# Rebalancing the first two blocks of a fused LM block: weight-split slots, scale computation, PV bank assignment and query-stack ownership

A Trainium2 kernel in raw Bass, reviewed for correctness before it was run.

## The reference

~~~python
import numpy as np
import jax
import jax.numpy as jnp
def _softmax(x, axis=-1):
    return jax.nn.softmax(x, axis=axis)
def _gelu(x):
    return jax.nn.gelu(x, approximate=True)
def _silu(x):
    return jax.nn.silu(x)
def _sigmoid(x):
    return jax.nn.sigmoid(x)
def _layernorm(x, axis=-1, eps=1e-05):
    m = jnp.mean(x, axis=axis, keepdims=True)
    v = jnp.var(x, axis=axis, keepdims=True)
    return (x - m) / jnp.sqrt(v + eps)
def _scatter_add(tgt, idx, src, axis=0):
    return tgt.at[idx].add(src)
def _segment_sum(src, seg, n):
    return jax.ops.segment_sum(src, seg, n)
kernel_name = 'mk_lm_tower_d1_tok_ids2048_r4_0e961c'
def setup_inputs(seed: int=0):
    np.random.seed(seed)
    _w = jnp.asarray
    def _rec_inputs():
        import jax
        import jax.numpy as jnp
        _rk = jax.random.key(seed)
        x = jax.random.randint(jax.random.fold_in(_rk, 1), (2, 1024), 0, 128, jnp.int32)
        return x
    x = _rec_inputs()
    def _L0_tok_setup():
        import jax, jax.numpy as jnp
        import numpy as np
        VOCAB = 128
        D_VIS = 512
        D_TXT = 512
        EPS = 1e-06
        VOCAB_OFFSET = 0
        def rms_norm(x, weight, eps):
            xf = x.astype(jnp.float32)
            var = jnp.mean(xf * xf, axis=-1, keepdims=True)
            normed = xf * jax.lax.rsqrt(var + eps)
            if weight is not None:
                normed = normed * weight.astype(jnp.float32)
            return normed.astype(x.dtype)
        key = jax.random.key(seed)
        k_ids, k_emb, k_w, k_proj = jax.random.split(key, 4)
        input_ids = jax.random.randint(k_ids, (8, 1024), 0, VOCAB, dtype=jnp.int64)
        emb_table = jax.random.normal(k_emb, (VOCAB, D_VIS), dtype=jnp.float32) * 0.02
        norm_weight = jnp.ones((D_VIS,), dtype=jnp.float32) + 0.01 * jax.random.normal(k_w, (D_VIS,), dtype=jnp.float32)
        proj_weight = jax.random.normal(k_proj, (D_TXT, D_VIS), dtype=jnp.float32) * 0.02
        return {'input_ids': input_ids, 'emb_table': emb_table, 'norm_weight': norm_weight, 'proj_weight': proj_weight}
    _L0_tok_all = _L0_tok_setup()
    _L0_tok_in = {k: v for k, v in _L0_tok_all.items() if k in ('emb_table', 'norm_weight', 'proj_weight')}
    del _L0_tok_all
    def _L0_attn_setup():
        import math
        import jax, jax.numpy as jnp
        import numpy as np
        B, T, D = (2, 512, 512)
        NH, NKV = (32, 8)
        HD = D // NH
        key = jax.random.key(seed)
        kx, kq, kk, kv, ko = jax.random.split(key, 5)
        s = 1.0 / math.sqrt(D)
        return {'x': jax.random.normal(kx, (B, T, D), dtype=jnp.float32), 'wq': jax.random.normal(kq, (D, NH * HD), dtype=jnp.float32) * s, 'wk': jax.random.normal(kk, (D, NKV * HD), dtype=jnp.float32) * s, 'wv': jax.random.normal(kv, (D, NKV * HD), dtype=jnp.float32) * s, 'wo': jax.random.normal(ko, (NH * HD, D), dtype=jnp.float32) * s}
    _L0_attn_all = _L0_attn_setup()
    _L0_attn_in = {k: v for k, v in _L0_attn_all.items() if k in ('wq', 'wk', 'wv', 'wo')}
    del _L0_attn_all
    def _L0_ffn_setup():
        import jax, jax.numpy as jnp
        import numpy as np
        DIM_IN = 512
        DIM_HIDDEN = 2048
        key = jax.random.key(seed)
        k_x, k_g, k_u, k_d = jax.random.split(key, 4)
        s_in = 1.0 / np.sqrt(DIM_IN)
        s_hid = 1.0 / np.sqrt(DIM_HIDDEN)
        x = jax.random.normal(k_x, (4, 512, DIM_IN), dtype=jnp.float32)
        w_gate = jax.random.uniform(k_g, (DIM_HIDDEN, DIM_IN), jnp.float32, -s_in, s_in)
        w_up = jax.random.uniform(k_u, (DIM_HIDDEN, DIM_IN), jnp.float32, -s_in, s_in)
        w_down = jax.random.uniform(k_d, (DIM_IN, DIM_HIDDEN), jnp.float32, -s_hid, s_hid)
        return {'x': x, 'w_gate': w_gate, 'w_up': w_up, 'w_down': w_down}
    _L0_ffn_all = _L0_ffn_setup()
    _L0_ffn_in = {k: v for k, v in _L0_ffn_all.items() if k in ('w_gate', 'w_up', 'w_down')}
    del _L0_ffn_all
    return {'x': x, 'L0_tok_emb_table': _L0_tok_in['emb_table'], 'L0_tok_norm_weight': _L0_tok_in['norm_weight'], 'L0_tok_proj_weight': _L0_tok_in['proj_weight'], 'L0_attn_wq': _L0_attn_in['wq'], 'L0_attn_wk': _L0_attn_in['wk'], 'L0_attn_wv': _L0_attn_in['wv'], 'L0_attn_wo': _L0_attn_in['wo'], 'L0_ffn_w_gate': _L0_ffn_in['w_gate'], 'L0_ffn_w_up': _L0_ffn_in['w_up'], 'L0_ffn_w_down': _L0_ffn_in['w_down']}
def reference(x, L0_tok_emb_table, L0_tok_norm_weight, L0_tok_proj_weight, L0_attn_wq, L0_attn_wk, L0_attn_wv, L0_attn_wo, L0_ffn_w_gate, L0_ffn_w_up, L0_ffn_w_down):
    import jax
    import jax.numpy as jnp
    def _L0_tok_ref(input_ids, emb_table, norm_weight, proj_weight):
        import jax, jax.numpy as jnp
        import numpy as np
        VOCAB = 128
        D_VIS = 512
        D_TXT = 512
        EPS = 1e-06
        VOCAB_OFFSET = 0
        def rms_norm(x, weight, eps):
            xf = x.astype(jnp.float32)
            var = jnp.mean(xf * xf, axis=-1, keepdims=True)
            normed = xf * jax.lax.rsqrt(var + eps)
            if weight is not None:
                normed = normed * weight.astype(jnp.float32)
            return normed.astype(x.dtype)
        hard_emb = emb_table[input_ids - VOCAB_OFFSET]
        hard_emb_norm = rms_norm(hard_emb, norm_weight, EPS)
        proj = jnp.einsum('bsd,ed->bse', hard_emb_norm, proj_weight)
        return rms_norm(proj, None, EPS)
    def _L0_attn_ref(x, wq, wk, wv, wo):
        import math
        import jax, jax.numpy as jnp
        import numpy as np
        B, T, D = (2, 512, 512)
        NH, NKV = (32, 8)
        HD = D // NH
        bsz, seqlen, _ = x.shape
        q = (x @ wq).reshape(bsz, seqlen, NH, HD).transpose(0, 2, 1, 3)
        k = (x @ wk).reshape(bsz, seqlen, NKV, HD).transpose(0, 2, 1, 3)
        v = (x @ wv).reshape(bsz, seqlen, NKV, HD).transpose(0, 2, 1, 3)
        rep = NH // NKV
        k = jnp.repeat(k, rep, axis=1)
        v = jnp.repeat(v, rep, axis=1)
        att = jnp.einsum('bhqd,bhkd->bhqk', q.astype(jnp.float32), k.astype(jnp.float32)) / math.sqrt(HD)
        mask = jnp.triu(jnp.ones((seqlen, seqlen), dtype=bool), k=1)
        att = jnp.where(mask[None, None, :, :], -jnp.inf, att)
        att = jax.nn.softmax(att, axis=-1)
        y = jnp.einsum('bhqk,bhkd->bhqd', att, v.astype(jnp.float32)).astype(q.dtype)
        y = y.transpose(0, 2, 1, 3).reshape(bsz, seqlen, NH * HD)
        return y @ wo
    def _L0_ffn_ref(x, w_gate, w_up, w_down):
        import jax, jax.numpy as jnp
        import numpy as np
        DIM_IN = 512
        DIM_HIDDEN = 2048
        gate = jnp.einsum('bsd,hd->bsh', x, w_gate)
        up = jnp.einsum('bsd,hd->bsh', x, w_up)
        gated = jax.nn.silu(gate) * up
        return jnp.einsum('bsh,dh->bsd', gated, w_down)
    h = _L0_tok_ref(x, L0_tok_emb_table, L0_tok_norm_weight, L0_tok_proj_weight)
    h = h + _L0_attn_ref(_layernorm(h, axis=-1), L0_attn_wq, L0_attn_wk, L0_attn_wv, L0_attn_wo)
    h = h + _L0_ffn_ref(_layernorm(h, axis=-1), L0_ffn_w_gate, L0_ffn_w_up, L0_ffn_w_down)
    return h
_drawn_inputs = setup_inputs
def setup_inputs(seed=0):
    import zlib
    import numpy as np
    out = dict(_drawn_inputs(seed))
    spreads = {}
    factors = {}
    for name, (base, spread) in spreads.items():
        noise = np.random.default_rng([zlib.crc32(name.encode()), seed]).standard_normal(out[name].shape)
        drawn = base * np.exp(spread * noise) if base else spread * noise
        out[name] = jnp.asarray(drawn.astype(out[name].dtype))
    for name, factor in factors.items():
        out[name] = (out[name] * factor).astype(out[name].dtype)
    return out
~~~

## The kernel before

This version passed the check below.

Parts that the change does not touch are left out, as marked.

~~~python
import concourse.bass as bass
from concourse import mybir
from contextlib import ExitStack
ALU = mybir.AluOpType
ACT = mybir.ActivationFunctionType
AX = mybir.AxisListType
F32 = mybir.dt.float32
F16 = mybir.dt.float16
BF16 = mybir.dt.bfloat16
I32 = mybir.dt.int32
U32 = mybir.dt.uint32
P = 128
B, SEQ, VOCAB, D = 2, 1024, 128, 512
HEADS, KV, HD = 32, 8, 16
HID = 2048
TOK = B * SEQ
DC = D // P
HC = HID // P
TILES = TOK // P
BLK = 256
TPB = BLK // P
BLOCKS = TOK // BLK
REP = HEADS // KV
UPT = KV
UPB = UPT * TPB
GW = REP * P
PVW = 2 * HD + 1
SLOTS = HC + 4 * TPB
CH = 1024
NCH = 24
SHIFT = 3 * CH
STK = 64
MROW = 48
RING = 3
VFW = HD + 1
HALF_PAIRS = (9, 11, 12, 13, 14, 15)
TAIL_PAIRS = (9,)
DVE_STACK = UPB + 6
EARLY = 8
EPS_RMS, EPS_LN = 1e-6, 1e-5
NEG = -3.0e38
X_UP = 2.0 ** 11
C_UP = 32.0
QKV_UP = 512.0
ONE_K = 2.0 ** 14
SEEN_MAX = 1.5
TINY = 1e-30
FIRST_SLOTS = dict(yt=(11, 18), wo=(13, 19), h1=(16, 20), ln=(17, 20), rs=(19, 20), xhat=(19, 20), xn=(20, 21), xl=(21, 21), fetch=(17, 20), m=(22, 3))
SECOND_SLOTS = dict(yt=(15, 20), wo=(16, 21), h1=(17, 21), ln=(17, 21), rs=(17, 21), xhat=(17, 21), xn=(19, 23), xl=(19, 23), fetch=(18, 22), m=(22, 3))
LATER_SLOTS = dict(yt=(13, 20), wo=(14, 21), h1=(15, 21), ln=(15, 21), rs=(16, 21), xhat=(16, 21), xn=(18, 23), xl=(18, 23), fetch=(18, 22), m=(22, 3))
HI_FIRST = {3: 0, 6: 1, 8: 2, 10: 3, 13: 4, 17: 5, 21: 6, 22: 7}
LOW_FIRST = {4: (0,), 7: (1,), 9: (2,), 11: (3,), 13: (4,), 21: (5,), 22: (6,), 23: (7,)}
HI_NEXT = dict(zip((0, 1, 3, 5, 7, 8, 10, 11, 13, 14, 15, 16, 17, 18, 19, 20), range(EARLY, NCH)))
FILL = {14: 2, 15: 2, 20: 8, 21: 5}
SECOND_MAX_SLOT = 4
WARM = 8
COUNT_ORDER = (0, 2, 1, 3)
WO_SCALE_SLOT = 0
WO_HIGH_SLOTS = (1, 2)
LEAD_FILL = 10
GU_FILL = {0: 16, 1: 14, 2: 10, 3: 9, **{s: 1 for s in range(4, 12)}}
GU_GRAM = {s: (32 + 8 * s, 40 + 8 * s) for s in range(4, 12)}
GU_DIAG_SLOT, GU_SUM_SLOT = 12, 13
WO_LOW_SLOTS = (5, 10)
GROUP_SLOTS = range(3, 6)
GRAM = {17: (0, 18), 18: (18, 34), 19: (34, 64)}
DN_BOUND_SLOT, DN_SUM_SLOT, DN_MAX_SLOT, DN_SCALE_SLOT = 20, 21, 22, 3
GU_SCALE_SLOT = 13
PIECES = ((0, 5), (5, 10), (10, 14), (14, 16))
RSQRT_MAGIC = float(0x5F3759DF - (1 << 22) - (1 << 31))
NEWTON = 3
def lm_block(nc, x_col, embT, emb, nw, projT, wqkv, wo, ffn_w, out, tok_tab, l_tab0, l_tab1, g_tab0, g_tab1):
    ctx = ExitStack()
    with ctx:
        def sb(name, width, dt):
            return ctx.enter_context(nc.sbuf_tensor(name, [P, width], dt))
        def sem(name):
            return ctx.enter_context(nc.semaphore(name))
        wbuf = sb("ffn_weights", 2 * NCH * CH + SHIFT, F16)
        gated = sb("gated_split", 2 * HC * BLK, F16)
        gth, gtl = (gated[:, i * HC * BLK:(i + 1) * HC * BLK].rearrange("p (j n) -> p j n", j=HC) for i in (0, 1))
# ... lines 82 to 84 left out
        xTh, xTl = ([act[:, b * 2048 + i * 1024:b * 2048 + (i + 1) * 1024].rearrange("p (c n) -> p c n", c=DC)
                     for b in (0, 1)] for i in (0, 1))
        h1 = [act[:, 4096 + i * 1024:4096 + (i + 1) * 1024].bitcast(F32) for i in range(4)]
        QG = [sb(f"token_rows{i}", 3072, F16) for i in range(TPB)]
        h0g = [QG[k][:, 2048:3072].bitcast(F32) for k in range(TPB)]
        Qst = sb("q_stack", RING * 256, F16)
        E = [sb(f"weights{i}", GW, F32) for i in range(RING)]
        WT = sb("weights_split", 2 * RING * GW, F16)
# ... lines 93 to 119 left out
        def half(i, h):
            return wbuf[:, i * 2 * CH + h * CH:i * 2 * CH + (h + 1) * CH]
        def gu_w(j, up, c, h):
            return half(j, h)[:, up * 512 + c * P:up * 512 + (c + 1) * P]
        def dn_w(j, h):
# ... lines 125 to 177 left out
        ps = ctx.enter_context(nc.psum_tensor("banks", [P, 8 * 512], F32))
# ... lines 179 to 184 left out
        def wo_bank(t):
            return b_S[0] if t == 1 else tail(t)
        def pv_bank(pair):
            if pair in TAIL_PAIRS:
                return b_tail
            return f_bank[1] if pair < UPB // 2 and pair % 2 == 1 else b_PV
        def wide(V):
            return V < 2 * UPB and V // 2 not in HALF_PAIRS
        def halves(V):
            return sum(not wide(u) for u in range(V))
        def lag(V):
            return 2 if wide(V) else 3
        def y_count(t):
            return t - TPB + 1
        def ev_slot(pair):
            return 2 * (pair % (UPB // 2)) + 1 + lag(2 * pair)
        x_in, emb_in, embT_in, nw_in, w_in, wo_in = (sem(n) for n in ("x_in", "emb_in", "embT_in", "nw_in", "wqkv_in", "wo_in"))
        proj_in = [sem(f"proj{i}_in") for i in range(DC)]
        ffn_in = [sem(f"ffn_pair{i}_in") for i in range(12)]
        consts, vstep = sem("consts"), sem("vector_step")
        tab = {n: sem("tab_" + n) for n in (
            "onehot", "counts", "counts_ev", "ssq", "pmean", "projc", "eT", "p", "pcT", "pcT_ev", "kv", "qm", "cols",
            "h0", "kh", "vh", "kl", "vl", "qh", "qlow", "zeroed", "ones", "qkv_sq", "qkv_sum", "wo_sq", "wo_sum", "scaled",
            "wo_hi", "wo_lo", "nseen", "diag",
            "key", "perm", "seen_mm", "index", "kn", "kn_ev", "kb", "kb_ev", "kb_ev_act", "qT", "qT_ev", "s_tab", "scan", "groups",
            "filler", "onsum", "vf", "gu_gram", "gu_diag", "gu_sum", "gu_scaled", "gstep", "gram", "dn_diag", "dn_sum", "dn_max", "dn_scaled")}
        tok_out, g_out = sem("token_table_written"), [sem(f"group_table{b}_written") for b in range(2)]
        l_out = [[sem(f"local_table{b}_{i}_written") for i in range(4)] for b in range(2)]
        split_hi, split_lo = sem("split_hi"), sem("split_lo")
        rows_in, mL_in, mG_in = ([sem(f"{n}{k}_in") for k in range(TPB)] for n in ("token_rows", "local_max", "group_max"))
        m_rdy, mstep = sem("m_ready"), sem("m_step")
        q_tr, q_st, scores, exp_done, w_rdy = (sem(n) for n in ("q_transposed", "q_stacked", "scores_ready", "exp_done", "w_ready"))
        wt_hi, wt_lo, pv_rdy, pv_ev = (sem(n) for n in ("wt_hi", "wt_lo", "pv_ready", "pv_evacuated"))
        rd_rdy, num_rdy, y_rdy = sem("rden_ready"), sem("num_ready"), sem("y_ready")
        yt_rdy, yt_hi, yt_lo = sem("yT_ready"), sem("yT_hi"), sem("yT_lo")
        wo_rdy, h1_rdy, xn_rdy = sem("wo_ready"), sem("h1_ready"), sem("xn_ready")
        xt_rdy, xt_hi, xt_lo = sem("xT_ready"), sem("xT_hi"), sem("xT_lo")
        gu_rdy, th_rdy, a_rdy, g2_rdy = sem("gu_ready"), sem("tanh_ready"), sem("act_gate_ready"), sem("gated_ready")
        gt_hi, gt_lo = sem("gated_hi"), sem("gated_lo")
        dn_rdy, fin_rdy = sem("down_ready"), sem("out_ready")
        stored = [sem("stored0"), sem("stored1")]
        def col(i, n=1):
# ... lines 227 to 232 left out
        POWQ, POWV, POWWO, POWG, POWD = 40, 42, 43, 44, 47
# ... lines 234 to 237 left out
        def _(sp):
# ... lines 239 to 252 left out
            def write_groups(b):
                g_dram = (g_tab0, g_tab1)[b].rearrange("(x j) h -> x (j h)", x=P)
                sp.wait_ge(tab["groups"], b + 1)
                sp.dma_start(g_dram, gpre[b]).then_inc(g_out[b], 16)
            sp.dma_start(t_wo, wo).then_inc(wo_in, 16)
            for i in range(4):
                load_pair(i)
# ... lines 260 to 265 left out
            write_local(1)
            sp.wait_ge(tab["wo_sq"], 1 + EARLY // 2)
            sp.wait_ge(tab["qkv_sq"], 3)
            load_pair(8)
# ... lines 270 to 275 left out
            for t in range(TILES):
                sp.wait_ge(fin_rdy, t + 1)
                sp.dma_start(out[t * P:(t + 1) * P, :], outs[t % 2]).then_inc(stored[t % 2], 16)
            for k in range(TPB):
                sp.wait_ge(stored[k], 16 * BLOCKS)
        @block.gpsimd
        def _(pool):
            g = nc.gpsimd
            g.iota(t_iota_r, [[1, P]], base=0, channel_multiplier=0, allow_small_or_imprecise_dtypes=True)
            g.iota(t_u256, [[1, 1]], base=0, channel_multiplier=1, allow_small_or_imprecise_dtypes=True).then_inc(consts, 1)
            g.memset(t_tri, 1.0).then_inc(tab["filler"], 1)
            g.memset(ones32, 1.0).then_inc(tab["ones"], 1)
            g.memset(ident[:, :], 0.0)
# ... lines 289 to 329 left out
            pool.wait_ge(tab["vl"], 1)
            g.tensor_tensor(Vf3[:, :, 0:HD], Va3[:, :, 0:HD], Va3[:, :, HD:2 * HD], ALU.add).then_inc(tab["vf"], 1)
            pool.wait_ge(tok_out, 16)
            pool.wait_ge(tab["index"], 1)
# ... lines 334 to 344 left out
            def phase(n, att, ffn, m):
                at = (FIRST_SLOTS, SECOND_SLOTS, LATER_SLOTS)[min(n, 2)]
                for s in range(SLOTS):
# ... lines 348 to 352 left out
                    if att and 1 <= s <= UPB and not wide(n * UPB + s - 1):
                        V = n * UPB + s - 1
# ... lines 355 to 388 left out
        def _(actq):
# ... lines 390 to 401 left out
            def weight_squares(i):
                lo, hi = ((256, 768), (0, 128), (128, 256))[i]
                a.activation((act[:, 8448:8448 + 2048], t_junk[:, 2560:3072], t_junk[:, 3072:3584])[i]
                             .rearrange("p (k n) -> p k n", k=DC), t_w[:, :, lo:hi], ACT.Square,
                             accum_out=pm[:, 32 + i:33 + i]).then_inc(tab["qkv_sq"], 1)
            actq.wait_ge(w_in, 16)
            weight_squares(1)
# ... lines 409 to 438 left out
            actq.wait_ge(wo_in, 16)
            a.activation(t_sq[:, 0:2 * CH], t_wo, ACT.Square, accum_out=pm[:, 35:36]).then_inc(tab["wo_sq"], 1)
            for i in range(EARLY // 2):
                actq.wait_ge(ffn_in[i], 16)
                if i > 0:
                    actq.wait_ge(tab["wo_sq"], i)
                a.activation(t_sq[:, (i + 1) % 2 * 2 * CH:((i + 1) % 2 + 1) * 2 * CH], raw_pair(i), ACT.Square, accum_out=pm[:, 36 + i:37 + i]).then_inc(tab["wo_sq"], 1)
            def wo_high(i):
                if i == 0:
                    actq.wait_ge(tab["scaled"], 1)
                w = DC * D // 2
                a.activation(Wo[:, i * w:(i + 1) * w], t_wo[:, i * w:(i + 1) * w], ACT.Copy, scale=s_wo).then_inc(tab["wo_hi"], 1)
            def split_high(i):
                actq.wait_ge(ffn_in[i // 2], 16)
                if i == 0:
                    actq.wait_ge(tab["scaled"], 1)
                if i == EARLY:
                    actq.wait_ge(tab["gu_scaled"], 2)
                if i == 16:
                    actq.wait_ge(tab["dn_scaled"], 1)
                if i >= 2:
                    actq.wait_ge(split_lo, i - 1)
                a.activation(half(i, 0), raw(i), ACT.Copy, scale=s_gu[i // EARLY] if i < 16 else s_d).then_inc(split_hi, 1)
            def stack(V):
                actq.wait_ge(q_tr, V + 1)
                if V >= RING:
                    actq.wait_ge(scores, V - RING + 1)
                r = V % RING
                a.activation(Qst[:, r * 256:(r + 1) * 256], b_Q[:, 0:256], ACT.Copy).then_inc(q_st, 1)
            def phase(n, att, ffn, m):
                at = (FIRST_SLOTS, SECOND_SLOTS, LATER_SLOTS)[min(n, 2)]
                for s in range(SLOTS):
                    if n == 1 and s == 0:
                        stack(UPB)
                    if att and s + 1 < UPB and n * UPB + s + 1 < DVE_STACK:
                        stack(n * UPB + s + 1)
                    if ffn and 1 <= s <= HC:
                        j = s - 1
                        i = m * HC + j
                        actq.wait_ge(gu_rdy, i + 1)
                        if i == 0:
                            actq.wait_ge(g_out[1], 16)
                        if i > 1:
                            actq.wait_ge(a_rdy, i - 1)
                        a.activation(th[j % 2], f_bank[j % 3][:, 0:BLK], ACT.Tanh, scale=c_tanh[j // EARLY]).then_inc(th_rdy, 1)
                    if att and s < UPB:
                        V = n * UPB + s
# ... lines 486 to 490 left out
                        a.activation(E[V % RING][:, :], b_S[V % 2], ACT.Exp, scale=c_exp).then_inc(exp_done, 1)
                    if ffn and 1 <= s <= HC:
                        j = s - 1
                        actq.wait_ge(g2_rdy, m * HC + j + 1)
                        a.activation(gth[:, j, :], g2[j % 2], ACT.Copy).then_inc(gt_hi, 1)
                    if att and 1 <= s <= UPB and not wide(n * UPB + s - 1):
                        V = n * UPB + s - 1
# ... lines 498 to 517 left out
                    for k in range(TPB):
# ... lines 519 to 526 left out
                        if att and s == at["xn"][k]:
# ... lines 528 to 532 left out
                            if n >= 2:
                                actq.wait_ge(gu_rdy, (n - 1) * HC)
                            a.activation(xTh[n % 2][:, :, k * P:(k + 1) * P], tail(t).rearrange("p (c n) -> p c n", c=DC),
                                         ACT.Copy, scale=X_UP).then_inc(xt_hi, 1)
                    if n == 0:
                        if s in WO_HIGH_SLOTS:
# ... lines 539 to 549 left out
        def _(dve):
# ... lines 551 to 595 left out
            link(v.tensor_tensor(t_onsum, on4[:, :, 0:2, :], on4[:, :, 2:4, :], ALU.add))
            v.tensor_tensor(t_onsum[:, :, 0, :], t_onsum[:, :, 0, :], t_onsum[:, :, 1, :], ALU.add).then_inc(tab["onsum"], 1)
            for k in range(DC):
                dve.wait_ge(tab["pmean"], k + 1)
# ... lines 600 to 660 left out
            def scan(b):
                L = (L0, L1)[b].rearrange("p (i j h) -> p i j h", i=16, j=8)
                S = ps[:, :].rearrange("p (h j i) -> p i j h", h=HEADS, j=8)
                dve.wait_ge(tab["s_tab"], b + 1)
                v.tensor_copy(L[:, 0], S[:, 0]).then_inc(tab["scan"], 1)
                for i in range(1, 16):
                    dve.wait_ge(tab["scan"], 16 * b + i)
                    v.tensor_tensor(L[:, i], S[:, i], L[:, i - 1], ALU.max).then_inc(tab["scan"], 1)
            def group_step(i, b=1):
                G = gpre[b].rearrange("p (j h) -> p j h", j=8)
                top = (L0, L1)[b].rearrange("p (i j h) -> p i j h", i=16, j=8)[:, 15]
                X = gtwo.rearrange("p (j h) -> p j h", j=8)
                if i == 0:
                    dve.wait_ge(tab["scan"], 16 * b + 16)
                    v.memset(G[:, 0, :], NEG)
                    for first in (G, X):
                        v.tensor_tensor(first[:, 1:3, :], top[:, 0:2, :], top[:, 0:1, :].broadcast_to([P, 2, HEADS]), ALU.max)
                    v.tensor_tensor(X[:, 3:8, :], top[:, 2:7, :], top[:, 1:6, :], ALU.max).then_inc(tab["gstep"], 1)
                elif i == 1:
                    dve.wait_ge(tab["gstep"], 2 * b + 1)
                    v.tensor_tensor(G[:, 3:8, :], X[:, 3:8, :], X[:, 1:6, :], ALU.max).then_inc(tab["gstep"], 1)
                else:
                    dve.wait_ge(tab["gstep"], 2 * b + 2)
                    v.tensor_tensor(G[:, 5:8, :], G[:, 5:8, :], G[:, 1:4, :], ALU.max).then_inc(tab["groups"], 1)
            def wo_scale():
                dve.wait_ge(tab["wo_sum"], 1)
                v.tensor_copy(pm[:, 44:45], f_bank[0][:, 0:1])
                link(v.tensor_reduce(pm[:, 45:46], f_bank[0][:, 1:1 + EARLY // 2], AX.X, ALU.add))
                root_powers(POWWO, pm[:, 44:46], 2)
                v.tensor_scalar(sc[:, 11:13], sc[:, 60:62], 2.0 ** 14, None, ALU.mult)
                v.tensor_scalar(r_ga, sc[:, 61:62], 1.0, None, ALU.mult)
                v.tensor_scalar(c_vo, pw(POWV), pw(POWWO), 2.0 ** -14 / QKV_UP, ALU.mult, ALU.mult).then_inc(tab["scaled"], 1)
            def wo_low(i):
                dve.wait_ge(tab["wo_hi"], i + 1)
                w = DC * D // 2
                v.scalar_tensor_tensor(Wo[:, DC * D + i * w:DC * D + (i + 1) * w], t_wo[:, i * w:(i + 1) * w], s_wo,
                                       Wo[:, i * w:(i + 1) * w], ALU.mult, ALU.subtract).then_inc(tab["wo_lo"], 1)
            def gate_up_diag():
                dve.wait_ge(tab["gu_gram"], 1)
                v.tensor_tensor(t_gu_diag, f_bank[2][:, 0:P], ident[:, :], ALU.mult).then_inc(tab["gu_diag"], 1)
            def weight_scales():
                dve.wait_ge(tab["gu_sum"], 1)
                link(v.tensor_reduce(pm[:, 46:47], b_tail[:, P:2 * P], AX.X, ALU.max))
                root_powers(POWG + 1, pm[:, 46:47], 1)
                v.tensor_scalar(s_gu[1], sc[:, 60:61], 2.0 ** 14, None, ALU.mult).then_inc(tab["gu_scaled"], 1)
                v.tensor_scalar(sc[:, 26:28], sc[:, POWG:POWG + 2], 2.0 ** -26, None, ALU.mult)
                v.tensor_tensor(sc[:, 30:31], pw(POWG), pw(POWG + 1), ALU.max)
                link(v.tensor_tensor(sc[:, 31:32], r_ga, sc[:, 60:61], ALU.min))
                v.tensor_scalar(c_gu, sc[:, 30:31], sc[:, 30:31], None, ALU.mult)
                link(v.tensor_scalar(sc[:, 32:34], sc[:, POWG:POWG + 2], sc[:, 31:32], None, ALU.mult))
                link(v.tensor_tensor(sc[:, 34:36], sc[:, 32:34], sc[:, 32:34], ALU.mult))
                v.tensor_scalar(sc[:, 28:30], sc[:, 34:36], 2.0 ** -47, None, ALU.mult).then_inc(tab["gu_scaled"], 1)
                dve.wait_ge(tab["gu_scaled"], 2)
            def down_bound():
                dve.wait_ge(tab["gram"], 1)
                v.tensor_tensor(t_diag32, f_bank[2][:, 0:P], ident[:, :], ALU.mult).then_inc(tab["dn_diag"], 1)
            def down_max():
                dve.wait_ge(tab["dn_sum"], 1)
                v.tensor_reduce(pm[:, 51:52], f_bank[2][:, P:2 * P], AX.X, ALU.max).then_inc(tab["dn_max"], 1)
            def down_scale():
                dve.wait_ge(tab["dn_max"], 1)
                root_powers(POWD, pm[:, 51:52], 1)
                v.tensor_scalar(s_d, sc[:, 60:61], 2.0 ** 14, None, ALU.mult)
                v.tensor_scalar(c_out, c_gu, pw(POWD), 2.0 ** -18, ALU.mult, ALU.mult).then_inc(tab["dn_scaled"], 1)
            scan(0)
            for i in range(3):
                group_step(i, 0)
            scan(1)
            def split_low(i):
                dve.wait_ge(split_hi, i + 1)
                if i > 0:
                    dve.wait_ge(split_lo, i)
                v.scalar_tensor_tensor(half(i, 1), raw(i), s_gu[i // EARLY] if i < 16 else s_d, half(i, 0), ALU.mult,
                                       ALU.subtract).then_inc(split_lo, 1)
            def place_max(t):
                k = t % TPB
                u = 16 * (t // TPB + 1)
                dve.wait_ge(mL_in[k], u)
                dve.wait_ge(mG_in[k], u)
                v.tensor_tensor(mL[k][:, :], mL[k][:, :], mG[k][:, :], ALU.max).then_inc(mstep, 1)
                dve.wait_ge(mstep, 2 * t + 1)
                dve.wait_ge(rows_in[k], u)
# ... lines 743 to 754 left out
            def store_rows(t):
                k = t % TPB
                dve.wait_ge(dn_rdy, t + 1)
                if t >= TPB:
                    dve.wait_ge(stored[k], 16 * (t // TPB))
                v.scalar_tensor_tensor(outs[k], f_bank[1 + k], c_out, h1[t % 4], ALU.mult, ALU.add).then_inc(fin_rdy, 1)
            def phase(n, att, ffn, m):
                at = (FIRST_SLOTS, SECOND_SLOTS, LATER_SLOTS)[min(n, 2)]
                for s in range(SLOTS):
                    if n == 2 and s == 0:
                        store_rows(0)
                    if n >= 2 and s == 0:
                        store_rows(n * TPB - 3)
                    if att and s + 1 < UPB and n * UPB + s + 1 >= DVE_STACK:
                        stack(n * UPB + s + 1)
                    if ffn and 1 <= s <= HC:
                        j = s - 1
                        i = m * HC + j
                        dve.wait_ge(th_rdy, i + 1)
                        v.scalar_tensor_tensor(ag[j % 2], th[j % 2], 1.0, f_bank[j % 3][:, 0:BLK], ALU.add,
                                               ALU.mult).then_inc(a_rdy, 1)
                        dve.wait_ge(a_rdy, i + 1)
                        if i > 1:
                            dve.wait_ge(gt_lo, i - 1)
                        v.scalar_tensor_tensor(g2[j % 2], f_bank[j % 3][:, BLK:2 * BLK], c_pair[j // EARLY], ag[j % 2],
                                               ALU.mult, ALU.mult).then_inc(g2_rdy, 1)
                    if att and s < UPB:
                        V = n * UPB + s
# ... lines 783 to 806 left out
                    for k in range(TPB):
# ... lines 808 to 812 left out
                        if att and s == at["h1"][k]:
# ... lines 814 to 817 left out
                            if t >= 4:
                                dve.wait_ge(fin_rdy, t - 3)
                            v.scalar_tensor_tensor(h1[t % 4], wo_bank(t), c_vo, h0g[k], ALU.mult, ALU.add).then_inc(h1_rdy, 1)
                        if att and s == at["ln"][k]:
                            dve.wait_ge(h1_rdy, t + 1)
                            link(v.bn_stats(ln[:, 0:6], h1[t % 4]))
                            link(v.bn_aggr(ln[:, 6:8], ln[:, 0:6]))
                            link(v.tensor_scalar(ln[:, 8:9], ln[:, 7:8], 0.5, 0.5 * EPS_LN, ALU.mult, ALU.add))
                        if att and s == at["rs"][k]:
                            rsqrt(ln[:, 8:9], ln[:, 9:10], ln[:, 10:11])
                        if att and s == at["xhat"][k]:
                            if t > 0:
                                dve.wait_ge(xt_rdy, t)
                            v.tensor_scalar(xn[:, :], h1[t % 4], ln[:, 6:7], ln[:, 9:10], ALU.subtract,
                                            ALU.mult).then_inc(xn_rdy, 1)
                        if att and s == at["xl"][k]:
                            dve.wait_ge(xt_hi, t + 1)
                            v.scalar_tensor_tensor(xTl[n % 2][:, :, k * P:(k + 1) * P], tail(t).rearrange("p (c n) -> p c n", c=DC),
                                                   X_UP, xTh[n % 2][:, :, k * P:(k + 1) * P], ALU.mult, ALU.subtract).then_inc(xt_lo, 1)
                    if att and s == at["m"][0] and n + 1 < BLOCKS:
                        place_max((n + 1) * TPB)
                    if att and n > 0 and s == at["m"][1]:
                        place_max(n * TPB + 1)
                    if ffn and m > 0 and s == 20:
                        store_rows(m * TPB)
                    if att and n > 0 and s == 23 and n + 1 < BLOCKS:
                        stack((n + 1) * UPB)
                    if n == 0 and s == GU_SCALE_SLOT:
                        weight_scales()
                    if n == 0:
                        for i in LOW_FIRST.get(s, ()):
                            split_low(i)
                        if s in GROUP_SLOTS:
                            group_step(s - GROUP_SLOTS[0])
                    if n == 1 and s - 1 in HI_NEXT:
                        split_low(HI_NEXT[s - 1])
                    if n == 0 and s == SECOND_MAX_SLOT:
                        place_max(1)
                    if n == 0 and s == WO_SCALE_SLOT:
                        wo_scale()
                    if n == 0 and s == GU_DIAG_SLOT:
                        gate_up_diag()
                    if n == 0 and s in WO_LOW_SLOTS:
# ... lines 861 to 874 left out
        def _(pe):
            t = nc.tensor
            on = t_on.rearrange("p (t u) -> p t u", t=TILES)
            pe.wait_ge(tab["filler"], 1)
            for _ in range(WARM):
                t.matmul(bank[7], t_onesrow, t_onesrow.unsqueeze(1).broadcast_to([P, 4, P]), start=True, stop=True)
# ... lines 881 to 883 left out
            for q in COUNT_ORDER:
                b, top = divmod(q, 2)
                if top:
                    pe.wait_ge(tab["onsum"], 1)
                    t.matmul(bank[q], t_onsum[:, b, 0, :], t_tri[:, P:P + 512], start=True, stop=False)
                for e in range(4):
# ... lines 890 to 923 left out
            pe.wait_ge(tab["ones"], 1)
            t.matmul(bank[2][:, 0:3], ones32, pm[:, 32:35], start=True, stop=True).then_inc(tab["qkv_sum"], 1)
            q_product(2)
            q_product(3).then_inc(tab["qm"], 1)
# ... lines 928 to 977 left out
            pe.wait_ge(tab["scan"], 32)
            pe.wait_ge(tab["wo_sq"], 1 + EARLY // 2)
            t.matmul(f_bank[0][:, 0:1 + EARLY // 2], ones32, pm[:, 35:36 + EARLY // 2], start=True, stop=True).then_inc(tab["wo_sum"], 1)
            def gate_up_gram(lo, hi):
                for u in range(lo, hi):
# ... lines 983 to 1012 left out
            def values(V):
# ... lines 1014 to 1016 left out
                if V % 2 == 0 and V >= UPB:
                    pe.wait_ge(pv_ev, V // 2 - (V // 2 - 1 in TAIL_PAIRS or V // 2 in TAIL_PAIRS))
                r = V % RING
                if wide(V):
                    pe.wait_ge(w_rdy, V + 1)
                    if V == 0:
                        pe.wait_ge(tab["vf"], 1)
                    for h in range(REP):
                        o = pv_bank(V // 2)[:, ((V % 2) * REP + h) * VFW:((V % 2) * REP + h + 1) * VFW]
                        last = t.matmul(o, E[r][:, h * P:(h + 1) * P], Vf3[:, gr, :], start=True, stop=True)
                    last.then_inc(pv_rdy, 1)
                    return
                pe.wait_ge(wt_lo, halves(V + 1))
                for h in range(REP):
                    o = pv_bank(V // 2)[:, ((V % 2) * REP + h) * PVW:((V % 2) * REP + h + 1) * PVW]
                    t.matmul(o, WTh[r][:, h * P:(h + 1) * P], Va3[:, gr, :], start=True, stop=False)
                    last = t.matmul(o, WTl[r][:, h * P:(h + 1) * P], Va3[:, gr, :], start=False, stop=True)
                last.then_inc(pv_rdy, 1)
            def gate_up(m, s):
                i = m * HC + s
                if s == 0:
                    pe.wait_ge(xt_hi, m * TPB + TPB)
                    pe.wait_ge(xt_lo, m * TPB + 1)
                    if m > 0:
                        pe.wait_ge(g2_rdy, i)
                if s == 2 and m == 0:
                    pe.wait_ge(tab["dn_max"], 1)
                if s in (1, 2) and m > 0:
                    pe.wait_ge(fin_rdy, (m - 1) * TPB + s)
                if s >= 3:
                    pe.wait_ge(g2_rdy, i - 2)
                if m == 0:
                    pe.wait_ge(split_lo, s + 1)
                for up in range(2):
                    o = f_bank[s % 3][:, up * BLK:(up + 1) * BLK]
                    for c in range(DC):
                        wh, wl = (gu_w(s, up, c, h) for h in (0, 1))
                        t.matmul(o, wh, xTh[m % 2][:, c, :], start=c == 0, stop=False)
                        t.matmul(o, wl, xTh[m % 2][:, c, :], start=False, stop=False)
                    if s == 0 and up == 0:
                        pe.wait_ge(xt_lo, m * TPB + TPB)
                    for c in range(DC):
                        last = t.matmul(o, gu_w(s, up, c, 0), xTl[m % 2][:, c, :], start=False, stop=c == DC - 1)
                last.then_inc(gu_rdy, 1)
            def phase(n, att, ffn, m):
                at = (FIRST_SLOTS, SECOND_SLOTS, LATER_SLOTS)[min(n, 2)]
                for s in range(SLOTS):
                    if ffn and m == 0 and s == 0:
                        gate_up(0, 0)
                        turn(UPB)
                    if att and s < UPB:
                        score(n * UPB + s)
                    if att and s + 1 < UPB:
                        turn(n * UPB + s + 1)
                    for u in range(UPB):
                        if att and s == u + lag(n * UPB + u):
                            values(n * UPB + u)
                    if n == 0 and s == GU_SUM_SLOT:
                        pe.wait_ge(tab["gu_diag"], 1)
                        t.matmul(b_tail[:, P:2 * P], ones32, t_gu_diag, start=True, stop=True).then_inc(tab["gu_sum"], 1)
                    for k in range(TPB):
                        tl = n * TPB + k
                        if att and s == at["yt"][k]:
                            if tl < TPB:
                                pe.wait_ge(pv_ev, 4 * tl + 4)
                            else:
                                pe.wait_ge(y_rdy, y_count(tl))
                            if tl > 1:
                                pe.wait_ge(xt_lo, tl)
                            if tl == TPB:
                                pe.wait_ge(pv_ev, TAIL_PAIRS[-1] + 1)
                            for c in range(DC):
                                last = t.transpose(tail(tl)[:, c * P:(c + 1) * P], y[k][:, c * P:(c + 1) * P], ident[:, :])
                            last.then_inc(yt_rdy, 1)
                        if att and s == at["wo"][k]:
                            if tl == 1:
                                pe.wait_ge(yt_hi, tl + 1)
# ... lines 1094 to 1107 left out
                        if att and s == at["xn"][k]:
                            pe.wait_ge(xn_rdy, tl + 1)
                            for c in range(DC):
                                last = t.transpose(tail(tl)[:, c * P:(c + 1) * P], xn[:, c * P:(c + 1) * P], ident[:, :])
                            last.then_inc(xt_rdy, 1)
                    if att and n > 0 and s == 23 and n + 1 < BLOCKS:
                        turn((n + 1) * UPB)
                    if n == 0:
                        narrow_fill(GU_FILL.get(s, 0))
                    if n == 0 and s in GU_GRAM:
                        last = gate_up_gram(*GU_GRAM[s])
                        if s == max(GU_GRAM):
                            last.then_inc(tab["gu_gram"], 1)
                    if n == 0 and s == DN_SUM_SLOT:
                        pe.wait_ge(tab["dn_diag"], 1)
                        t.matmul(f_bank[2][:, P:2 * P], ones32, t_diag32, start=True, stop=True).then_inc(tab["dn_sum"], 1)
                    if n == 0:
                        for _ in range(FILL.get(s, 0)):
                            t.matmul(f_bank[2] if s < min(GRAM) else f_bank[1], id16[:, :], cT[:, 0:512], start=True, stop=True)
                    if n == 0 and s in GRAM:
                        for u in range(*GRAM[s]):
                            if u % 16 == 0:
                                pe.wait_ge(ffn_in[8 + u // 16], 16)
                            w = raw_pair(8 + u // 16).bitcast(BF16)[:, 2 * (u % 16) * P + 1:2 * (u % 16 + 1) * P:2]
                            last = t.matmul(f_bank[2][:, 0:P], w, w, start=u == 0, stop=u == 63)
                        if s == max(GRAM):
                            last.then_inc(tab["gram"], 1)
                    if ffn and s < HC and (m > 0 or s > 0):
                        gate_up(m, s)
                    if ffn and m == 0 and s >= HC:
                        q = s - HC
                        pe.wait_ge(gt_lo, 2 * q + 2)
                        pe.wait_ge(split_lo, 16 + q + 1)
                        for k in range(TPB):
                            if q == 0:
                                pe.wait_ge(g2_rdy, 14 + k)
                            for j in (2 * q, 2 * q + 1):
                                o = f_bank[1 + k]
                                hh, hl = (w[:, j, k * P:(k + 1) * P] for w in (gth, gtl))
                                t.matmul(o, hh, dn_w(j, 0), start=j == 0, stop=False)
                                t.matmul(o, hh, dn_w(j, 1), start=False, stop=False)
                                last = t.matmul(o, hl, dn_w(j, 0), start=False, stop=j == HC - 1)
                            if q == 7:
                                last.then_inc(dn_rdy, 1)
                    if ffn and m > 0 and s >= HC:
                        k, q = divmod(s - HC, 4)
                        if q == 0:
                            pe.wait_ge(g2_rdy, m * HC + 14 + k)
                        if k == 0:
                            pe.wait_ge(gt_lo, m * HC + 4 * q + 4)
# ... lines 1158 to 1172 left out
def kernel(**inputs):
# ... lines 1174 to 1196 left out
    for name, a in lay.items():
        a = np.ascontiguousarray(a)
        arrays[f"in_{name}"] = a
        args.append(nc.dram_tensor(f"in_{name}", a.shape, mybir.dt.from_np(a.dtype), kind="ExternalInput").ap())
    args.append(nc.dram_tensor("out_rows_dram", (TOK, D), F32, kind="ExternalOutput").ap())
    args.append(nc.dram_tensor("token_table", (VOCAB, 1536), F32).ap())
    for b in range(B):
        args.append(nc.dram_tensor(f"local_table{b}", (VOCAB * VOCAB, HEADS), F32).ap())
    for b in range(B):
        args.append(nc.dram_tensor(f"group_table{b}", (VOCAB * 8, HEADS), F32).ap())
# ... lines 1207 to 1210 left out
~~~

## The change

The change shortens the transition from the attention-only first block to the second block, where attention and FFN overlap. It moves the first FFN weight splits (chunks 0 to 10) later, and divides the gate/up scale work into an early maximum that frees PSUM and a later scale computation. More pairs of block 1 take the wide PV path, with alternate pairs placed in the tail bank. ScalarE stacks queries for blocks 0 and 1 and VectorE does so afterwards, while the first gate/up products are cut in halves so that query transposes and scores can start earlier.

~~~diff
--- before.py
+++ after.py
@@ -32,11 +32,10 @@
 STK = 64
 MROW = 48
 RING = 3
 VFW = HD + 1
-HALF_PAIRS = (9, 11, 12, 13, 14, 15)
-TAIL_PAIRS = (9,)
-DVE_STACK = UPB + 6
+HALF_PAIRS = (9, 11, 13, 15)
+TAIL_PAIRS = (9, 11, 13)
 EARLY = 8
 EPS_RMS, EPS_LN = 1e-6, 1e-5
 NEG = -3.0e38
 X_UP = 2.0 ** 11
@@ -44,29 +43,29 @@
 QKV_UP = 512.0
 ONE_K = 2.0 ** 14
 SEEN_MAX = 1.5
 TINY = 1e-30
-FIRST_SLOTS = dict(yt=(11, 18), wo=(13, 19), h1=(16, 20), ln=(17, 20), rs=(19, 20), xhat=(19, 20), xn=(20, 21), xl=(21, 21), fetch=(17, 20), m=(22, 3))
+FIRST_SLOTS = dict(yt=(11, 18), wo=(13, 19), h1=(16, 20), ln=(17, 20), rs=(19, 20), xhat=(19, 20), xn=(20, 21), xl=(21, 21), fetch=(17, 20), m=(21, 3))
 SECOND_SLOTS = dict(yt=(15, 20), wo=(16, 21), h1=(17, 21), ln=(17, 21), rs=(17, 21), xhat=(17, 21), xn=(19, 23), xl=(19, 23), fetch=(18, 22), m=(22, 3))
 LATER_SLOTS = dict(yt=(13, 20), wo=(14, 21), h1=(15, 21), ln=(15, 21), rs=(16, 21), xhat=(16, 21), xn=(18, 23), xl=(18, 23), fetch=(18, 22), m=(22, 3))
-HI_FIRST = {3: 0, 6: 1, 8: 2, 10: 3, 13: 4, 17: 5, 21: 6, 22: 7}
-LOW_FIRST = {4: (0,), 7: (1,), 9: (2,), 11: (3,), 13: (4,), 21: (5,), 22: (6,), 23: (7,)}
-HI_NEXT = dict(zip((0, 1, 3, 5, 7, 8, 10, 11, 13, 14, 15, 16, 17, 18, 19, 20), range(EARLY, NCH)))
-FILL = {14: 2, 15: 2, 20: 8, 21: 5}
+HI_FIRST = {7: 0, 11: 1, 13: 2, 16: 3, 17: 4}
+LOW_FIRST = {8: (0,), 12: (1,), 13: (2,), 21: (3,), 22: (4,), 23: (5,)}
+HI_NEXT = {i - 6: i for i in range(6, NCH)}
+FILL = {20: 6, 21: 5}
 SECOND_MAX_SLOT = 4
 WARM = 8
 COUNT_ORDER = (0, 2, 1, 3)
 WO_SCALE_SLOT = 0
 WO_HIGH_SLOTS = (1, 2)
-LEAD_FILL = 10
-GU_FILL = {0: 16, 1: 14, 2: 10, 3: 9, **{s: 1 for s in range(4, 12)}}
+LEAD_FILL = 6
+GU_FILL = {0: 14, 1: 12, 2: 9, 3: 9}
 GU_GRAM = {s: (32 + 8 * s, 40 + 8 * s) for s in range(4, 12)}
-GU_DIAG_SLOT, GU_SUM_SLOT = 12, 13
+GU_DIAG_SLOT, GU_SUM_SLOT = 11, 12
 WO_LOW_SLOTS = (5, 10)
 GROUP_SLOTS = range(3, 6)
-GRAM = {17: (0, 18), 18: (18, 34), 19: (34, 64)}
+GRAM = {17: (0, 10), 18: (10, 22), 19: (22, 64)}
 DN_BOUND_SLOT, DN_SUM_SLOT, DN_MAX_SLOT, DN_SCALE_SLOT = 20, 21, 22, 3
-GU_SCALE_SLOT = 13
+GU_SCALE_SLOT = 12
 PIECES = ((0, 5), (5, 10), (10, 14), (14, 16))
 RSQRT_MAGIC = float(0x5F3759DF - (1 << 22) - (1 << 31))
 NEWTON = 3
 def lm_block(nc, x_col, embT, emb, nw, projT, wqkv, wo, ffn_w, out, tok_tab, l_tab0, l_tab1, g_tab0, g_tab1):
@@ -206,9 +205,9 @@
             "onehot", "counts", "counts_ev", "ssq", "pmean", "projc", "eT", "p", "pcT", "pcT_ev", "kv", "qm", "cols",
             "h0", "kh", "vh", "kl", "vl", "qh", "qlow", "zeroed", "ones", "qkv_sq", "qkv_sum", "wo_sq", "wo_sum", "scaled",
             "wo_hi", "wo_lo", "nseen", "diag",
             "key", "perm", "seen_mm", "index", "kn", "kn_ev", "kb", "kb_ev", "kb_ev_act", "qT", "qT_ev", "s_tab", "scan", "groups",
-            "filler", "onsum", "vf", "gu_gram", "gu_diag", "gu_sum", "gu_scaled", "gstep", "gram", "dn_diag", "dn_sum", "dn_max", "dn_scaled")}
+            "filler", "onsum", "vf", "gu_gram", "gu_diag", "gu_sum", "gu_max", "gu_scaled", "gstep", "gram", "dn_diag", "dn_sum", "dn_max", "dn_scaled")}
         tok_out, g_out = sem("token_table_written"), [sem(f"group_table{b}_written") for b in range(2)]
         l_out = [[sem(f"local_table{b}_{i}_written") for i in range(4)] for b in range(2)]
         split_hi, split_lo = sem("split_hi"), sem("split_lo")
         rows_in, mL_in, mG_in = ([sem(f"{n}{k}_in") for k in range(TPB)] for n in ("token_rows", "local_max", "group_max"))
@@ -469,9 +468,10 @@
                 at = (FIRST_SLOTS, SECOND_SLOTS, LATER_SLOTS)[min(n, 2)]
                 for s in range(SLOTS):
                     if n == 1 and s == 0:
                         stack(UPB)
-                    if att and s + 1 < UPB and n * UPB + s + 1 < DVE_STACK:
+                        split_high(5)
+                    if att and n <= 1 and s + 1 < UPB:
                         stack(n * UPB + s + 1)
                     if ffn and 1 <= s <= HC:
                         j = s - 1
                         i = m * HC + j
@@ -697,11 +697,13 @@
                                        Wo[:, i * w:(i + 1) * w], ALU.mult, ALU.subtract).then_inc(tab["wo_lo"], 1)
             def gate_up_diag():
                 dve.wait_ge(tab["gu_gram"], 1)
                 v.tensor_tensor(t_gu_diag, f_bank[2][:, 0:P], ident[:, :], ALU.mult).then_inc(tab["gu_diag"], 1)
+            def gate_up_max():
+                dve.wait_ge(tab["gu_sum"], 1)
+                v.tensor_reduce(pm[:, 46:47], b_tail[:, P:2 * P], AX.X, ALU.max).then_inc(tab["gu_max"], 1)
             def weight_scales():
-                dve.wait_ge(tab["gu_sum"], 1)
-                link(v.tensor_reduce(pm[:, 46:47], b_tail[:, P:2 * P], AX.X, ALU.max))
+                dve.wait_ge(tab["gu_max"], 1)
                 root_powers(POWG + 1, pm[:, 46:47], 1)
                 v.tensor_scalar(s_gu[1], sc[:, 60:61], 2.0 ** 14, None, ALU.mult).then_inc(tab["gu_scaled"], 1)
                 v.tensor_scalar(sc[:, 26:28], sc[:, POWG:POWG + 2], 2.0 ** -26, None, ALU.mult)
                 v.tensor_tensor(sc[:, 30:31], pw(POWG), pw(POWG + 1), ALU.max)
@@ -764,9 +766,9 @@
                     if n == 2 and s == 0:
                         store_rows(0)
                     if n >= 2 and s == 0:
                         store_rows(n * TPB - 3)
-                    if att and s + 1 < UPB and n * UPB + s + 1 >= DVE_STACK:
+                    if att and n > 1 and s + 1 < UPB:
                         stack(n * UPB + s + 1)
                     if ffn and 1 <= s <= HC:
                         j = s - 1
                         i = m * HC + j
@@ -842,8 +844,10 @@
                         store_rows(m * TPB)
                     if att and n > 0 and s == 23 and n + 1 < BLOCKS:
                         stack((n + 1) * UPB)
                     if n == 0 and s == GU_SCALE_SLOT:
+                        gate_up_max()
+                    if n == 1 and s == 0:
                         weight_scales()
                     if n == 0:
                         for i in LOW_FIRST.get(s, ()):
                             split_low(i)
@@ -1031,24 +1035,25 @@
                     o = pv_bank(V // 2)[:, ((V % 2) * REP + h) * PVW:((V % 2) * REP + h + 1) * PVW]
                     t.matmul(o, WTh[r][:, h * P:(h + 1) * P], Va3[:, gr, :], start=True, stop=False)
                     last = t.matmul(o, WTl[r][:, h * P:(h + 1) * P], Va3[:, gr, :], start=False, stop=True)
                 last.then_inc(pv_rdy, 1)
-            def gate_up(m, s):
+            def gate_up(m, s, ups=(0, 1)):
                 i = m * HC + s
-                if s == 0:
-                    pe.wait_ge(xt_hi, m * TPB + TPB)
-                    pe.wait_ge(xt_lo, m * TPB + 1)
-                    if m > 0:
-                        pe.wait_ge(g2_rdy, i)
-                if s == 2 and m == 0:
-                    pe.wait_ge(tab["dn_max"], 1)
-                if s in (1, 2) and m > 0:
-                    pe.wait_ge(fin_rdy, (m - 1) * TPB + s)
-                if s >= 3:
-                    pe.wait_ge(g2_rdy, i - 2)
-                if m == 0:
-                    pe.wait_ge(split_lo, s + 1)
-                for up in range(2):
+                if ups[0] == 0:
+                    if s == 0:
+                        pe.wait_ge(xt_hi, m * TPB + TPB)
+                        pe.wait_ge(xt_lo, m * TPB + 1)
+                        if m > 0:
+                            pe.wait_ge(g2_rdy, i)
+                    if s == 2 and m == 0:
+                        pe.wait_ge(tab["dn_max"], 1)
+                    if s in (1, 2) and m > 0:
+                        pe.wait_ge(fin_rdy, (m - 1) * TPB + s)
+                    if s >= 3:
+                        pe.wait_ge(g2_rdy, i - 2)
+                    if m == 0:
+                        pe.wait_ge(split_lo, s + 1)
+                for up in ups:
                     o = f_bank[s % 3][:, up * BLK:(up + 1) * BLK]
                     for c in range(DC):
                         wh, wl = (gu_w(s, up, c, h) for h in (0, 1))
                         t.matmul(o, wh, xTh[m % 2][:, c, :], start=c == 0, stop=False)
@@ -1056,15 +1061,19 @@
                     if s == 0 and up == 0:
                         pe.wait_ge(xt_lo, m * TPB + TPB)
                     for c in range(DC):
                         last = t.matmul(o, gu_w(s, up, c, 0), xTl[m % 2][:, c, :], start=False, stop=c == DC - 1)
-                last.then_inc(gu_rdy, 1)
+                if ups[-1] == 1:
+                    last.then_inc(gu_rdy, 1)
             def phase(n, att, ffn, m):
                 at = (FIRST_SLOTS, SECOND_SLOTS, LATER_SLOTS)[min(n, 2)]
                 for s in range(SLOTS):
                     if ffn and m == 0 and s == 0:
-                        gate_up(0, 0)
+                        gate_up(0, 0, (0,))
                         turn(UPB)
+                        gate_up(0, 0, (1,))
+                    if ffn and m == 0 and s == 1:
+                        gate_up(0, 1, (0,))
                     if att and s < UPB:
                         score(n * UPB + s)
                     if att and s + 1 < UPB:
                         turn(n * UPB + s + 1)
@@ -1132,9 +1141,9 @@
                             last = t.matmul(f_bank[2][:, 0:P], w, w, start=u == 0, stop=u == 63)
                         if s == max(GRAM):
                             last.then_inc(tab["gram"], 1)
                     if ffn and s < HC and (m > 0 or s > 0):
-                        gate_up(m, s)
+                        gate_up(m, s, (1,) if m == 0 and s == 1 else (0, 1))
                     if ffn and m == 0 and s >= HC:
                         q = s - HC
                         pe.wait_ge(gt_lo, 2 * q + 2)
                         pe.wait_ge(split_lo, 16 + q + 1)
~~~

## The check

The check is the build for the chip, then a run in the instruction-level simulator with its race detector on. The run must end, and the outputs must be finite and agree with the reference within bounds. The ways it can end:

A. it passes
B. a data race: two accesses to the same memory (SBUF, PSUM or DRAM) that nothing orders, a PSUM bank conflict among them
C. a semaphore race: a wait that different increments can meet, or an increment or clear that is not ordered with a wait and can change what the wait sees
D. deadlock or hang: instructions wait on each other for ever, whether the build finds the cycle, the simulator stops, or the run times out
E. NaN or inf turns up in an output or on the way
F. wrong values: finite, but they differ from the reference by more than the check allows
G. a read of memory that was never written or still holds another tile's data, or an access out of bounds
H. the build refuses the kernel: no space, an operand or instruction that the hardware rules do not allow, or a check of the builder such as low-precision accumulation
I. the chip stops the program with an error

## The review, before the run

**Scale constants across engines (least trusted).** `weight_scales()` used to run on VectorE at block 0, slot 13. It now runs at `if n == 1 and s == 0`. It writes `sc[:, 26:28]` as a power times `2.0 ** -26`. The definition of `c_tanh` is not shown, but that factor is exactly 1/(2 · X_UP · 2^14), and no other visible write fits a two-entry tanh scale.

ScalarE reads the constant in `ACT.Tanh, scale=c_tanh[j // EARLY]`, first at n=1, s=1 (j=0). That instruction's visible waits are `gu_rdy >= 1` and `g_out[1] >= 16`. The `a_rdy` wait starts only at i=2.

- `gu_rdy` 1 comes from `gate_up(0, 0, (1,))`. Its chain waits on `xt_hi`, `xt_lo >= 2` and `split_lo >= 1`, plus whatever `turn(16)` waits for, presumably the row maximum. On VectorE these end at block 0, slot 21.
- `g_out[1]` follows the group steps at block 0, slot 5.
- ScalarE's earlier waits in block 1 reach no further. `split_high(5)` needs `split_lo >= 4` and `split_high(6)` needs `split_lo >= 5`, which is block 0, slot 22. The stacks and `exp(16)` depend on PE and the rings.
- `split_high(8)` does wait for `gu_scaled >= 2`, but it is at slot 2, after tanh 0 and, if it keeps its place late in the slot, after tanh 1.

The old placement was ordered implicitly: `xt_lo` at slot 21 came after slot 13 in VectorE's program. The new placement loses that edge and adds no wait. VectorE's closing `dve.wait_ge(tab["gu_scaled"], 2)` orders only VectorE. The Trainium skill's "The Big Picture" page says engines run in parallel and synchronise only through semaphores.

The timing is close. VectorE sits at block 0, slot 23 until ScalarE's `split_high(5)`. It then does a 1024-wide split, unit 16 and the root chain. ScalarE meanwhile does stack(17), exp(16), split_high(6), stack(18) and tanh. Either access can come first. If tanh comes first, the column has probably never been written and reads as NaN.

**Deadlock around `split_low(5)`.** VectorE waits at n=0, s=23 for `split_high(5)` at n=1, s=0 on ScalarE, behind `stack(16)` and PE `turn(16)`. These need `place_max(2)` (moved to slot 21) and `xt_lo >= 2` (slot 21), both earlier on VectorE. There is no cycle.

**Weight halves.** Assuming raw chunks sit `SHIFT` above their halves, `half(i,0)` overwrites `raw(i-2)` and is guarded by `split_lo >= i-1`. `half(i,1)` overwrites `raw(i-1)` and is guarded by `split_lo >= i`. Chunks 0–4, 5 and 6–23 are each split once, in order. `split_low(i)` runs at slot i−5 of block 1, ahead of `gate_up(0, i)`.

**PV banks.** The waits for pairs 9 to 15 are `pv_ev` 8, 9, 10, 11, 12, 13 and 15. Pair 11 needs pair 9 out of `b_tail` (10), and pair 13 needs pair 11 (12). Pairs 12 and 14 need pairs 10 and 12 out of `b_PV`. All hold. The transpose of tile 2 waits for `TAIL_PAIRS[-1] + 1 = 14`, and pair 13's evacuation slot is 14, before PE slot 15. Mixed lags keep units ascending on PE.

**`b_tail` for the gate/up maximum.** The sum is at PE slot 12 and is read at VectorE slot 12. The next writer is `yt(1)` at slot 18, after `values(15)`, which follows later VectorE weights. Safe.

**Query stack.** ScalarE does units through 31 and VectorE from 32. `turn(32)` should follow the last ScalarE stack, so increments of `q_st` stay ordered.

**Split gate/up.** `gu_rdy` is incremented once per chunk. The waits run with the first half, and each half of the bank is its own closed accumulation group. `f_bank[1]` is evacuated before `yt(1)`.

**Gram ranges.** The ranges 0–10–22–64 cover all steps, with start at 0 and stop at 63.

**Numerics.** The formulas are unchanged. `pm[:, 46:47]` has no other visible writer before block 1.

Chances: A 0.10, B 0.64, C 0.02, D 0.06, E 0.09, F 0.03, G 0.05, H 0.01, I 0.00.

Forecast: B

## The result

The version read memory that it had not written, or went out of bounds.

~~~text
RuntimeError: Attempt to read data for sbuf tensor scales (id: 37) accessed memory that's uninitialized
~~~

## The repair

A later version passed the same check. Against the failing version:

~~~diff
--- before.py
+++ after.py
@@ -472,18 +472,19 @@
                         split_high(5)
                     if att and n <= 1 and s + 1 < UPB:
                         stack(n * UPB + s + 1)
                     if ffn and 1 <= s <= HC:
                         j = s - 1
                         i = m * HC + j
                         actq.wait_ge(gu_rdy, i + 1)
                         if i == 0:
                             actq.wait_ge(g_out[1], 16)
+                            actq.wait_ge(tab["gu_scaled"], 2)
                         if i > 1:
                             actq.wait_ge(a_rdy, i - 1)
                         a.activation(th[j % 2], f_bank[j % 3][:, 0:BLK], ACT.Tanh, scale=c_tanh[j // EARLY]).then_inc(th_rdy, 1)
                     if att and s < UPB:
                         V = n * UPB + s
                         actq.wait_ge(scores, V + 1)
                         if V >= RING and wide(V - RING):
                             actq.wait_ge(pv_rdy, V - RING + 1)
                         elif V >= RING:
~~~

## Why

The fault is a lost ordering between VectorE and ScalarE on the tanh scale. `weight_scales()` holds the only visible write of two scale columns: `v.tensor_scalar(sc[:, 26:28], sc[:, POWG:POWG + 2], 2.0 ** -26, None, ALU.mult)`. ScalarE reads the scale in `a.activation(th[j % 2], f_bank[j % 3][:, 0:BLK], ACT.Tanh, scale=c_tanh[j // EARLY])`. The definition of `c_tanh` is left out. That it is these columns is inferred from the factor, from the index `j // EARLY`, and from where the repair puts its wait.

Before the change `weight_scales()` ran on VectorE in block 0 at slot 13. The order against the tanh was implied. VectorE finished `weight_scales()` and later, at slot 21, made the increments of `xt_lo`. TensorE waited for `xt_lo` to reach 2 before it finished the first gate/up product, and ScalarE waited for `gu_rdy`.

Of that function the change leaves only `gate_up_max()` in block 0, and moves the rest behind `if n == 1 and s == 0:`. The `xt_lo` increments now come before the write in VectorE's program, so `gu_rdy` proves nothing about the scale.

The first tanh is at block 1, slot 1, with j = 0 and i = 0.

- It waits for `gu_rdy >= 1`. TensorE issues `gate_up(0, 0, (1,))`, which makes that increment, before `score(16)`. ScalarE's `exp(16)` at slot 0 waits for that score, so the increment is already there when ScalarE reaches the tanh.
- It waits for `g_out[1] >= 16`, whose source is the group steps of block 0, slots 3 to 5.
- It does not wait for `gu_scaled`. ScalarE's only visible wait on it is in `split_high(8)`, which `HI_NEXT = {i - 6: i for i in range(6, NCH)}` appears to put at slot 2; ScalarE's own use of that table is left out.

VectorE meanwhile must pass `split_low(5)`, which waits for ScalarE's `split_high(5)` at the start of block 1. It then does its slot-0 work and the `root_powers` chain before it writes columns 26 and 27. In the simulated run ScalarE evidently came first. The column had never been written, so the tool reported "Attempt to read data for sbuf tensor scales (id: 37) accessed memory that's uninitialized".

The repair is one line under `if i == 0:`, `actq.wait_ge(tab["gu_scaled"], 2)`. The second increment sits on the write of `sc[:, 28:30]`, which follows the write of `sc[:, 26:28]` through linked VectorE instructions. All later tanh instructions follow the first in ScalarE's program. This cures the fault: it adds the missing edge and does not merely fill the column. It closes no cycle, because VectorE's slot 0 precedes every wait on `th_rdy`, and the repaired version passed.

The repair leaves the other parts of the change as they were: `TAIL_PAIRS`, the split slots, stack ownership and the halved `gate_up`. They did not need correction for this check.

The message names neither the instruction nor the column, and no trace is shown, so the exact interleaving is not settled. That `scales` is the tensor behind `sc` is inferred too.

## On a chip

Probably yes: the missing wait is in the code, and the Trainium skill's "The Big Picture" page says engines run in parallel and synchronise only through semaphores. If ScalarE arrived first, the tanh would be scaled by whatever bytes the column held, and the FFN gate could be wrong for the chunks read early, without an error. Whether ScalarE wins on a chip is not shown.

## The review in hindsight

The review named the cause exactly: the moved write of `sc[:, 26:28]`, the tanh at n=1, s=1, and no `gu_scaled` wait on ScalarE before it. It chose letter B, and gave G 0.05.

The step that went wrong is "Either access can come first. If tanh comes first, the column has probably never been written and reads as NaN." That no wait fixes the order was right, but the review took a report of an unordered access as the first outcome. It also treated the other order as a NaN, where the tool refuses the read outright.

Two facts in the printed code pointed further. The column has one visible write in the whole kernel, so a reader that arrives early meets unwritten memory and not an old value. And the first tanh has no visible wait left that reaches this write: `gate_up(0, 0, (1,))` stands before `score(16)` on TensorE, so `gu_rdy` is met by the time `exp(16)` ends. VectorE still has its unit work and the whole `root_powers` chain ahead of the write. That leaned towards ScalarE arriving first, though parts of both slot bodies are left out and the printed lines do not prove it.

## What to carry to other kernels

When a computation moves later in one engine's program, list every reader of its results on other engines and find the wait that covers each one at the new position. An edge that held only because an unrelated increment came later in the same program disappears when the move passes that increment. If the value is written only once, a reader that gets ahead touches unwritten memory, so the first report can be an uninitialised read and not a race.
